# A change to a kernel

A Trainium2 kernel in raw Bass. Each change is traced through the code before it is run; then its result is given, and at the end why.

## The kernel

This version passes the check below. Parts that the changes do not touch are left out, as marked.

~~~python
from contextlib import ExitStack
import concourse.bass as bass
from concourse import mybir
F32 = mybir.dt.float32
BF16 = mybir.dt.bfloat16
I32 = mybir.dt.int32
ALU = mybir.AluOpType
ACT = mybir.ActivationFunctionType
AX = mybir.AxisListType
P = 128
HEADS = 8
GROUP = 8
SUB = GROUP // 2
STREAMS = 8
# ... lines 15 to 20 stand in the diff
RESET_AT = 400
NO_COL = 1 << 20
def layer_kernel(nc, x, src, dst, edge_bias, Wq, bq, Wk, bk, Wv, bv, Wo, bo, ln1_g, ln1_b,
                 ln2_g, ln2_b, W1, b1, W2, b2, out):
    L, C = x.shape
    E = src.shape[0]
    HID = W1.shape[1]
    D = C // HEADS
    NT = L // P
    KT = C // P
    HT = HID // P
    HI = L // LO
    COLS = E // P
    STEPS = COLS // STREAMS
    SPI = STEPS // NT
# ... lines 36 to 45 stand in the diff
    records = nc.dram_tensor("records", [NBLK * GROUP, REC], F32, kind="Internal").ap()
    row_info = nc.dram_tensor("row_info", [L, 4], F32, kind="Internal").ap()
    row_key = nc.dram_tensor("row_key", [L], F32, kind="Internal").ap()
    rows_ranked = nc.dram_tensor("rows_ranked", [L, 4], F32, kind="Internal").ap()
    n_groups = nc.dram_tensor("n_groups", [1, NT], I32, kind="Internal").ap()
    qx = nc.dram_tensor("qx", [L, 2 * C], F32, kind="Internal").ap()
    kv = nc.dram_tensor("kv", [L, 2 * C], F32, kind="Internal").ap()
    blocks = records.rearrange("(n g) r -> n (g r)", g=GROUP)
    with ExitStack() as ctx:
        def sb(name, shape, dt=F32):
            return ctx.enter_context(nc.sbuf_tensor(name, shape, dt))
        def sem(name):
            return ctx.enter_context(nc.semaphore(name))
        region_a = sb("region_a", [P, 2 * GROUP * 2 * C])
        KV = [region_a[:, h * GROUP * 2 * C:(h + 1) * GROUP * 2 * C].rearrange("p (s c) -> p s c", s=GROUP)
# ... lines 61 to 65 left out
        x_in = region_a[:, COLS * (HEADS + 6):COLS * (HEADS + 6) + C]
        region_b = sb("region_b", [P, KT * C + KT * HID + HT * C])
        Wqkv = region_b[:, 0:3 * KT * C].rearrange("p (w k n) -> p w k n", w=3, k=KT)
        keys_all = region_b[:, 3 * KT * C:3 * KT * C + L]
# ... lines 70 to 76 stand in the diff
            pos_c[0] += words
            return v
        srcb = [part(STREAMS * P) for _ in range(2)]
        hib = [part(STREAMS * P)[0:HI, :] for _ in range(2)]
# ... lines 81 to 83 left out
        table_sb = part(STREAMS * LO)[0:HI, :]
        qx_row, kv_row = part(2 * C), part(2 * C)
        z1, zT1 = part(C), part(C)
# ... lines 87 to 99 stand in the diff
        lo_oh = [sb(f"lo_oh{i}", [P, STREAMS, LO], BF16) for i in range(2)]
        rank_w = sb("rank_w", [P, STREAMS])
# ... lines 102 to 104 left out
        iota_f = sb("iota_f", [P, P])
        part_i = sb("part_i", [P, 1], I32)
        part_f = sb("part_f", [P, 1])
        ident = sb("ident", [P, P])
# ... lines 109 to 116 stand in the diff
        hist = sb("hist", [HI, STREAMS, LO])
        start_tab = sb("start_tab", [HI, STREAMS, LO])
# ... lines 119 to 142 left out
        b1_half = sb("b1_half", [P, HT])
        stats = sb("stats", [P, 6])
# ... lines 145 to 151 stand in the diff
        rec = [sb(f"rec{i}", [P, GROUP, REC]) for i in range(2)]
        sc = [sb(f"sc{i}", [P, GROUP + 1, HEADS]) for i in range(2)]
        pr = [sb(f"pr{i}", [P, GROUP + 1, HEADS]) for i in range(2)]
        m_run = sb("m_run", [P, HEADS])
        m_new = sb("m_new", [P, HEADS])
        l_run = sb("l_run", [P, HEADS])
        l_sum = sb("l_sum", [P, HEADS])
        l_inv = sb("l_inv", [P, HEADS])
        bank = [ctx.enter_context(nc.psum_tensor(f"bank{i}", [P, 512], F32)) for i in range(8)]
        count_ps = bank[0][0:HI, :]
# ... lines 162 to 168 stand in the diff
        names = """kv00 kv01 kv10 kv11 rec_loaded src_loaded edges_loaded weights_loaded consts_a pad_ready
            table_cleared keys_ready turned turned_sb turned_out onehots_free onehots_ready hist_done prefix_in
# ... lines 171 to 205 stand in the diff
            with eng.Else():
                tile(0)
        @block.sync
        def _(sp):
# ... lines 210 to 249 left out
            with sp.Fori(0, NT) as it:
# ... lines 251 to 263 left out
                sp.sem_inc(S["sp_held"], 1)
                sp.dma_start(qx[bass.ts(it, P), 0:C], qx_row[:, 0:C]).then_inc(S["qkv_out"], 16)
                sp.dma_start(kv[bass.ts(it, P), :], kv_row).then_inc(S["qkv_out"], 16)
            sp.wait_ge(S["x_out"], 16 * NT)
            sp.wait_ge(S["phase1_pe"], 1)
            sp.wait_ge(S["phase1_dve"], 1)
            sp.dma_start(Wo_sb, Wo.rearrange("(k p) n -> p k n", p=P)).then_inc(S["weights2"], 16)
            sp.dma_start(W1_sb, W1.rearrange("(k p) n -> p k n", p=P)).then_inc(S["weights2"], 16)
            sp.dma_start(W2_sb, W2.rearrange("(k p) n -> p k n", p=P)).then_inc(S["weights2"], 16)
# ... lines 273 to 279 stand in the diff
                sp.wait_ge(S["row_used"], t)
                sp.dma_start(row_w[:, :], rows_ranked[bass.ts(t, P), :]).then_inc(S["row_loaded"], 16)
        @block.gpsimd
        def _(pool):
            def hold(semaphore, value):
                pool.wait_ge(semaphore, value)
                pool.sem_inc(S["pool_held"], 1)
            pool.iota(iota_i[:, :], pattern=[[1, P]], base=0, channel_multiplier=0).then_inc(S["consts_a"], 1)
            pool.iota(part_i[:, :], pattern=[[0, 1]], base=0, channel_multiplier=1).then_inc(S["consts_a"], 1)
            pool.iota(rid_i[:, :], pattern=[[1, LO]], base=0, channel_multiplier=LO).then_inc(S["consts_a"], 1)
            pool.memset(pad_rec[:, :, 0:HEADS], PAD_BIAS).then_inc(S["pad_ready"], 1)
            pool.memset(pad_rec[:, :, HEADS:HEADS + 1].bitcast(I32), NO_COL).then_inc(S["pad_ready"], 1)
# ... lines 292 to 310 left out
            pool.wait_ge(S["qkv_out"], 32 * NT)
            pool.wait_ge(S["x_out"], 16 * NT)
# ... lines 313 to 315 left out
            groups = pool.alloc_register("pool_groups")
            n_rec = pool.alloc_register("pool_recs")
            n_idx = pool.alloc_register("pool_idx")
# ... lines 319 to 349 stand in the diff
                    hold(S["rec_loaded"], pool.snap(n_rec) * 16)
                    hold(S["quiet"], pool.snap(n_resets))
                    pool.drain()
                    pool.dma_reset(range(DMA_COUNTS[0].num, DMA_COUNTS[-1].num + 1))
                    pool.sem_clear(range(DMA_COUNTS[0].num, DMA_COUNTS[-1].num + 1))
                    pool.reg_mov(n_rec, 0)
                    pool.reg_mov(since, 0)
# ... lines 357 to 384 stand in the diff
                pool.wait_ge(S["out_ready"], i + 1)
                pool.indirect_dma_start(out, bass.IndirectOffsetOnAxis(ap=out_idx[:, 0:1], axis=0),
                                        out_w, None).then_inc(S["out_sent"], 16)
            hold(S["rec_loaded"], pool.snap(n_rec) * 16)
            pool.wait_ge(S["out_sent"], 16 * NT)
        @block.scalar
        def _(act):
            for i, to in enumerate((qx_row, kv_row)):
                for b0 in range(0, TB, 4):
                    w = min(4, TB - b0) * P
                    act.wait_ge(S["turned"], i * ((TB + 3) // 4) + b0 // 4 + 1)
                    last = act.copy(to[:, b0 * P:b0 * P + w], bank[2 * i + b0 // 4][:, 0:w])
# ... lines 397 to 401 left out
            with act.Fori(0, NT) as it:
# ... lines 403 to 420 left out
                for c in range(KT):
                    last = act.activation(zT1[:, c * P:(c + 1) * P], turn_ps[:, c * P:(c + 1) * P], ACT.Identity,
                                          bias=ln1_cols[:, 1, c:c + 1], scale=ln1_cols[:, 0, c:c + 1])
# ... lines 424 to 428 left out
                for w, to in enumerate((qx_row[:, 0:C], kv_row[:, 0:C], kv_row[:, C:2 * C])):
                    act.wait_ge(S["qkv_done"], it * 3 + w + 1)
                    act.activation(to, qkv_ps[w][:, :], ACT.Copy, scale=SCALE if w == 0 else 1.0).then_inc(S["qkv_sb"], 1)
            act.drain()
            act.mul(b1_half[:, :], b1_col[:, :], 0.5).then_inc(S["phase1_act"], 1)
            act.drain()
            act.wait_ge(S["ng_out"], 16)
# ... lines 436 to 442 stand in the diff
                act.wait_ge(S["scT_ready"], n + 1)
                act.copy(scT_sb, scT_ps).then_inc(S["scT_sb_ready"], 1)
# ... lines 445 to 476 stand in the diff
                                          bias=ln2_cols[:, 1, c:c + 1], scale=ln2_cols[:, 0, c:c + 1])
                last.then_inc(S["z2_sb"], 1)
            def hidden(k):
                act.wait_ge(S["h_done"], k)
                for c in range(HT):
                    ps = h_ps[c // 4][:, (c % 4) * P:(c % 4 + 1) * P]
# ... lines 483 to 518 stand in the diff
                dve.wait_ge(semaphore, value)
                dve.sem_inc(S["dve_held"], 1)
# ... lines 521 to 524 left out
            dve.memset(zeros_bf[:, :], 0.0)
            dve.memset(ones[:, :], 1.0)
# ... lines 527 to 537 stand in the diff
            dve.wait_ge(S["src_loaded"], 16)
            dve.tensor_copy(src_f, int_a)
            dve.tensor_scalar(int_b, int_a, LO.bit_length() - 1, None, ALU.arith_shift_right)
# ... lines 541 to 649 left out
            def reset():
                with dve.If(dve.snap(loads[0]) > RESET_AT):
                    dve.reg_add(n_resets, n_resets, 1)
                    dve.drain().then_inc(S["quiet"], 1)
                    hold(S["restarted"], dve.snap(n_resets))
                    for r in loads:
                        dve.reg_mov(r, 0)
            def heads(ap):
                return ap.rearrange("p (h d) -> p h d", h=HEADS)
            def products(h):
                n = dve.snap(n_prods)
                loaded = dve.snap(loads[h]) * (16 * SUB) + 16 * SUB
# ... lines 662 to 670 stand in the diff
                n = dve.snap(n_acc)
# ... lines 672 to 736 stand in the diff
                dve.drain()
# ... lines 738 to 766 stand in the diff
            for i, of in enumerate((src_f, hi_f)):
                for b in range(TB):
                    last = pe.transpose(bank[2 * i + b // 4][:, (b % 4) * P:(b % 4 + 1) * P], of[:, b * P:(b + 1) * P], ident[:, :])
                    if b % 4 == 3 or b == TB - 1:
                        last.then_inc(S["turned"], 1)
            pe.wait_ge(S["turned_sb"], 2)
            pe.matmul(count_ps, zeros_bf[:, 0:HI], zeros_bf[:, :], start=True, stop=True)
            pe.sem_inc(S["onehots_free"], 2)
            pe.sem_inc(S["srcb_used"], 2)
            def count(b):
                for s in range(STREAMS):
                    last = pe.matmul(count_ps[:, s * LO:(s + 1) * LO], hi_oh[b][:, s, :], lo_oh[b][:, s, :],
# ... lines 779 to 825 left out
            pe.wait_ge(S["qkv_done"], 3 * NT)
            pe.sem_inc(S["phase1_pe"], 1)
            pe.wait_ge(S["qkv_sb"], 3 * NT)
            pe.wait_ge(S["sel_free"], STEPS + 1)
            pe.wait_ge(S["weights2"], 48)
            pe.wait_ge(S["ng_out"], 16)
            groups = pe.alloc_register("pe_groups")
            n_scT = pe.alloc_register("pe_scT")
# ... lines 834 to 854 stand in the diff
                pe.wait_ge(S["vT_sb_ready"], n + 1)
                pe.wait_ge(S["acc_taken"], n)
                for c in range(KT):
# ... lines 858 to 884 stand in the diff
                pe.matmul(wo_ps[:, :], ident[:, :], x_w, start=False, stop=False)
                pe.wait_ge(S["att_sb"], k)
# ... lines 887 to 897 stand in the diff
                        last = pe.matmul(h_ps[m // 4][:, (m % 4) * P:(m % 4 + 1) * P], W1_sb[:, c, m * P:(m + 1) * P],
                                         z2T[:, c * P:(c + 1) * P], start=c == 0, stop=c == KT - 1)
                last.then_inc(S["h_done"], 1)
            def down(k):
                pe.wait_ge(S["s_ready"], k)
                pe.matmul(y_ps[:, :], ones[:, :], bias2[:, C:2 * C], start=True, stop=False)
                pe.matmul(y_ps[:, :], ident[:, :], s_w, start=False, stop=False)
                pe.wait_ge(S["h_ready"], k)
                for m in range(HT):
                    last = pe.matmul(y_ps[:, :], hT[:, m * P:(m + 1) * P], W2_sb[:, m, :], start=False, stop=m == HT - 1)
# ... lines 908 to 927 stand in the diff
    "Wq", "bq", "Wk", "bk", "Wv", "bv", "Wo", "bo", "ln1_g", "ln1_b", "ln2_g", "ln2_b", "W1", "b1", "W2", "b2")]
def kernel(**inputs):
# ... lines 930 to 944 left out
~~~

## The check

Each version is built for the chip and then run in the instruction-level simulator with its race detector on. The run must end, and the outputs must be finite and agree with the reference within bounds. A version can fail by a data race, a semaphore race, a deadlock, NaN or inf, wrong values, a read of memory that it has not written, or a refusal by the build. The simulator fills memory that was never written with NaN and refuses most reads of bytes that still belong to an earlier tile.

## Change 1, to the kernel above

~~~diff
--- before.py
+++ after.py
@@ -15,6 +15,8 @@
 REC = 12
 LO = 64
 EPS = 1e-5
+PAIRS = GROUP // 2
+PEEL = 5
 PAD_BIAS = -3.0e38
 FLOOR = -1.0e38
 TINY = 1.0e-30
@@ -36,10 +38,11 @@
     TB = COLS // P
     RPP = L // P
     NBLK = E // GROUP + 2 * L
-    SH = GROUP * HEADS
+    SH = SUB * HEADS
+    FOLD = P // SH
     PADN = 96
     SCALE = float(D) ** -0.5
-    assert 2 * SH == P
+    assert FOLD == 4 and D % FOLD == 0 and NT > 1
     assert SPI % 2 == 0 and SPI * NT == STEPS and (NBLK * GROUP) % (P * PADN) == 0
     srcT = nc.dram_tensor("srcT", [COLS, P], F32, kind="Internal").ap()
     hiT = nc.dram_tensor("hiT", [COLS, P], F32, kind="Internal").ap()
@@ -70,7 +73,7 @@
         Wo_sb = region_b[:, 0:KT * C].rearrange("p (k n) -> p k n", k=KT)
         W1_sb = region_b[:, KT * C:KT * C + KT * HID].rearrange("p (k n) -> p k n", k=KT)
         W2_sb = region_b[:, KT * C + KT * HID:].rearrange("p (k n) -> p k n", k=HT)
-        region_c = sb("region_c", [P, 13440])
+        region_c = sb("region_c", [P, 13568])
         pos_c = [0]
         def part(words):
             v = region_c[:, pos_c[0]:pos_c[0] + words]
@@ -87,13 +90,13 @@
         greater = part(L // 2).bitcast(BF16)
         used_sort = pos_c[0]
         pos_c[0] = 0
-        q_w, x_w, stage = part(C), part(C), part(2 * C)
+        q_w, x_w, row_qx = part(C), part(C), part(2 * C)
         acc, att, attT = part(C), part(C), part(C)
         s_w, z2, z2T, out_w = part(C), part(C), part(C), part(C)
         th, hb, hT = part(HID), part(HID), part(HID)
         prods = part(GROUP * C).rearrange("p (s c) -> p s c", s=GROUP)
-        scT_sb, vT_sb = part(P), part(C)
-        assert max(used_sort, pos_c[0]) <= 13440
+        scT_sb, vT_sb = part(2 * P), part(C)
+        assert max(used_sort, pos_c[0]) <= 13568
         pad_rec = sb("pad_rec", [P, PADN, REC])
         rec_w = [sb(f"rec_w{i}", [P, STREAMS, REC]) for i in range(2)]
         hi_oh = [sb(f"hi_oh{i}", [P, STREAMS, HI], BF16) for i in range(2)]
@@ -109,8 +112,8 @@
         tri = sb("tri", [P, P])
         triT = sb("triT", [P, P])
         fold = sb("fold", [P, SH])
-        part_half = sb("part_half", [P, 1])
-        half_i = sb("half_i", [P, 1], I32)
+        quarter_f = sb("quarter_f", [P, 1])
+        quarter_i = sb("quarter_i", [P, 1], I32)
         ones = sb("ones", [1, P])
         zeros_bf = sb("zeros_bf", [P, STREAMS * LO], BF16)
         eps_t = sb("eps_t", [P, 1])
@@ -145,7 +148,7 @@
         mv = sb("mv", [P, 2])
         std = sb("std", [P, 1])
         rstd = sb("rstd", [P, 1])
-        perm = sb("perm", [P, NT + 1])
+        perm = sb("perm", [P, NT + 2])
         row_w = sb("row_w", [P, 4])
         idx = [sb(f"idx{i}", [P, 1], I32) for i in range(2)]
         out_idx = sb("out_idx", [P, 1], I32)
@@ -162,7 +165,7 @@
         sel_ps = [bank[1], bank[6]]
         turn_ps = bank[2]
         qkv_ps = bank[3:6]
-        scT_ps, sc_ps = bank[0][:, 0:P], bank[4][:, 0:SH]
+        scT_ps, sc_ps = bank[0][:, 0:2 * P], bank[4][:, 0:2 * SH]
         vT_ps, acc_ps = bank[1], bank[7]
         wo_ps = y_ps = bank[3]
         h_ps = bank[5:7]
@@ -171,35 +174,34 @@
             prefix_out info_ready info_out keys_loaded srcb0 srcb1 srcb_used hit_ready g_done sel_free oh1_ready
             counted1 table_ready pos_ready rec_ready scat0 scat1 x_loaded stats1 std1 z1_ready z1_turned z1_sb x_out
             qkv_done qkv_sb qkv_out rank_ready ranked ranked_loaded ng_ready ng_out phase1_dve phase1_act
-            phase1_pe weights2 row_loaded row_used stage_loaded q_ready x_ready idx_set bias_used prods_ready scT_ready
-            scT_sb_ready sc_summed sc_ready p_ready v_dve v_act y_taken summed0 summed1 vT_sb_ready acc_ready acc_taken
+            phase1_pe weights2 row_loaded row_used qx_loaded x_ready idx_set bias_used prods_ready scT_ready
+            scT_sb_ready sc_summed sc_ready p_ready v_dve v_act y_taken summed vT_sb_ready acc_ready acc_taken
             att_ready att_turned
             att_sb wo_done z2_ready z2_turned z2_sb h_done h_act h_ready y_done out_ready out_sent consts_c
-            q_used s_ready quiet restarted pool_held dve_held sp_held stats_end stats_mid std_end std_mid""".split()
+            s_ready quiet restarted pool_held dve_held sp_held stats_end stats_mid std_end std_mid""".split()
         S = {n: sem(n) for n in names}
         SRCB = [S["srcb0"], S["srcb1"]]
         SCAT = [S["scat0"], S["scat1"]]
         DMA_COUNTS = [S[n] for n in ("kv00", "kv01", "kv10", "kv11", "rec_loaded")]
         KVS = [[S["kv00"], S["kv01"]], [S["kv10"], S["kv11"]]]
-        SUMMED = [S["summed0"], S["summed1"]]
         block = ctx.enter_context(nc.Block())
         def load_count(eng, t):
             return eng.value_load(n_groups[0:1, bass.ds(t, 1)], min_val=1, max_val=NBLK)
-        def tile_groups(eng, n, f, body, between=None, after=None, reset=None):
-            body(f, first=True, more=n > 1, at_reset=False)
-            if between:
-                between()
-            with eng.If(n > 1):
-                body(1 - f, first=False, more=n > 2, at_reset=True)
-            if after:
-                after()
-            with eng.If(n > 2):
-                with eng.Fori(1, (n + 1) // 2) as i:
+        def tile_groups(eng, n, f, body, alone, reset=None):
+            body(f, 0)
+            for g in range(1, PEEL):
+                with eng.If(n > g):
+                    body((f + g) % 2, g)
+                with eng.Else():
+                    alone(g)
+            assert PEEL % 2
+            with eng.If(n > PEEL):
+                with eng.Fori(PEEL // 2, n // 2) as i:
                     if reset:
                         reset()
-                    body(f, first=False, more=n > i * 2 + 1, at_reset=False)
-                    with eng.If(n > i * 2 + 1):
-                        body(1 - f, first=False, more=n > i * 2 + 2, at_reset=True)
+                    body(1 - f, PEEL)
+                    with eng.If(n > i * 2 + 2):
+                        body(f, PEEL)
         def by_half(eng, groups, tile):
             with eng.If(eng.snap(groups) % 2 > 0):
                 tile(1)
@@ -273,7 +275,7 @@
             sp.wait_ge(S["ranked"], 16 * RPP)
             sp.dma_start(ranked_sb[:, :, :], rows_ranked.rearrange("(t p) w -> t p w", p=P)).then_inc(S["ranked_loaded"], 16)
             with nc.allow_non_contiguous_dma(reason="one word a row"):
-                sp.dma_start(perm[:, 1:], rows_ranked[:, 0:1].rearrange("(t p) w -> p (t w)", p=P)).then_inc(S["ranked_loaded"], 16)
+                sp.dma_start(perm[:, 2:], rows_ranked[:, 0:1].rearrange("(t p) w -> p (t w)", p=P)).then_inc(S["ranked_loaded"], 16)
                 sp.wait_ge(S["ng_ready"], 1)
                 sp.dma_start(n_groups.rearrange("a t -> t a"), ng_i[:, :]).then_inc(S["ng_out"], 16)
             with sp.Fori(0, NT) as t:
@@ -319,31 +321,42 @@
             n_out = pool.alloc_register("pool_outs")
             since = pool.alloc_register("pool_since")
             n_resets = pool.alloc_register("pool_resets")
-            for r in (groups, n_rec, n_idx, n_out, since, n_resets):
+            n_tiles = pool.alloc_register("pool_tiles")
+            for r in (n_tiles, groups, n_rec, n_idx, n_out, since, n_resets):
                 pool.reg_mov(r, 0)
             def load_records(h):
                 pool.reg_add(n_rec, n_rec, 1)
                 pool.indirect_dma_start(rec[h][:, :, :].rearrange("p s r -> p (s r)"), None, blocks,
                                         bass.IndirectOffsetOnAxis(ap=idx[h][:, 0:1], axis=0)).then_inc(S["rec_loaded"], 16)
-            def body(h, first, more, at_reset):
+            def send():
+                with pool.If(pool.snap(n_tiles) > 2):
+                    hold(S["out_ready"], pool.snap(n_out) + 1)
+                    pool.reg_add(n_out, n_out, 1)
+                    pool.indirect_dma_start(out, bass.IndirectOffsetOnAxis(ap=out_idx[:, 0:1], axis=0),
+                                            out_w, None).then_inc(S["out_sent"], 16)
+            def body(h, stage):
                 g = pool.snap(groups)
                 k = pool.snap(n_idx)
                 hold(S["rec_loaded"], pool.snap(n_rec) * 16)
-                for a in range(2):
-                    hold(SUMMED[a], g)
-                    for s in range(a * SUB, (a + 1) * SUB):
-                        pool.indirect_dma_start(KV[h][:, s, :], None, kv,
-                                                bass.IndirectOffsetOnAxis(ap=rec[h][:, s, HEADS:HEADS + 1].bitcast(I32), axis=0),
-                                                bounds_check=L - 1, oob_is_err=False).then_inc(KVS[h][a], 16)
+                for s in range(GROUP):
+                    if s % 2 == 0:
+                        hold(S["summed"], g * PAIRS + s // 2 + 1)
+                    pool.indirect_dma_start(KV[h][:, s, :], None, kv,
+                                            bass.IndirectOffsetOnAxis(ap=rec[h][:, s, HEADS:HEADS + 1].bitcast(I32), axis=0),
+                                            bounds_check=L - 1, oob_is_err=False).then_inc(KVS[h][s // SUB], 16)
                 pool.reg_add(groups, groups, 1)
                 if h == 0:
                     pool.reg_add(since, since, 1)
-                with pool.If(more):
-                    pool.tensor_scalar(idx[1 - h][:, :], idx[h][:, :], 1.0, row_w[:, 2:3], ALU.add, ALU.min).then_inc(S["idx_set"], 1)
-                    pool.reg_add(n_idx, n_idx, 1)
-                    hold(S["idx_set"], k + 1)
-                    hold(S["bias_used"], g + 1)
-                    load_records(1 - h)
+                pool.tensor_scalar(idx[1 - h][:, :], idx[h][:, :], 1.0, row_w[:, 2:3], ALU.add, ALU.min).then_inc(S["idx_set"], 1)
+                pool.reg_add(n_idx, n_idx, 1)
+                hold(S["idx_set"], k + 1)
+                hold(S["bias_used"], g + 1)
+                load_records(1 - h)
+                if stage == PEEL - 2:
+                    send()
+            def alone(stage):
+                if stage == PEEL - 2:
+                    send()
             def reset():
                 with pool.If(pool.snap(since) > RESET_AT):
                     pool.reg_add(n_resets, n_resets, 1)
@@ -357,28 +370,24 @@
                     pool.drain().then_inc(S["restarted"], 1)
             with pool.Fori(0, NT) as t:
                 n = load_count(pool, t)
+                pool.reg_add(n_tiles, n_tiles, 1)
                 hold(S["row_loaded"], t * 16 + 16)
                 hold(S["x_ready"], t)
-                pool.indirect_dma_start(stage, None, qx,
-                                        bass.IndirectOffsetOnAxis(ap=row_w[:, 0:1].bitcast(I32), axis=0)).then_inc(S["stage_loaded"], 16)
+                pool.indirect_dma_start(row_qx, None, qx,
+                                        bass.IndirectOffsetOnAxis(ap=row_w[:, 0:1].bitcast(I32), axis=0)).then_inc(S["qx_loaded"], 16)
                 def first_records(f):
                     k = pool.snap(n_idx)
                     pool.tensor_copy(idx[f][:, :], row_w[:, 1:2].bitcast(I32)).then_inc(S["idx_set"], 1)
                     pool.reg_add(n_idx, n_idx, 1)
                     hold(S["idx_set"], k + 1)
+                    hold(S["rec_loaded"], pool.snap(n_rec) * 16)
                     hold(S["bias_used"], pool.snap(groups))
                     load_records(f)
-                def send():
-                    with pool.If(t > 1):
-                        hold(S["out_ready"], pool.snap(n_out) + 1)
-                        pool.reg_add(n_out, n_out, 1)
-                        pool.indirect_dma_start(out, bass.IndirectOffsetOnAxis(ap=out_idx[:, 0:1], axis=0),
-                                                out_w, None).then_inc(S["out_sent"], 16)
                 def tile(f):
                     first_records(f)
-                    tile_groups(pool, n, f, body, between=send, reset=reset)
+                    tile_groups(pool, n, f, body, alone, reset)
                 by_half(pool, groups, tile)
-                hold(S["stage_loaded"], t * 16 + 16)
+                hold(S["qx_loaded"], t * 16 + 16)
                 hold(S["idx_set"], pool.snap(n_idx))
                 pool.engine_nop().then_inc(S["row_used"], 1)
             for i in range(max(NT - 2, 0), NT):
@@ -436,7 +445,8 @@
             groups = act.alloc_register("act_groups")
             n_scT = act.alloc_register("act_scT")
             n_vT = act.alloc_register("act_vT")
-            for r in (groups, n_scT, n_vT):
+            n_end = act.alloc_register("act_end")
+            for r in (groups, n_scT, n_vT, n_end):
                 act.reg_mov(r, 0)
             def take_scT():
                 n = act.snap(n_scT)
@@ -445,32 +455,17 @@
                 act.reg_add(n_scT, n_scT, 1)
             def take_vT():
                 n = act.snap(n_vT)
-                act.wait_ge(SUMMED[1], n + 2)
+                act.wait_ge(S["summed"], n * PAIRS + 3 * PAIRS)
                 act.wait_ge(S["acc_ready"], n)
                 act.copy(vT_sb, vT_ps[:, :]).then_inc(S["vT_sb_ready"], 1)
                 act.reg_add(n_vT, n_vT, 1)
-            def body(h, first, more, at_reset):
-                g = act.snap(groups)
-                if not first:
-                    take_vT()
-                act.wait_ge(S["sc_ready"], g + 1)
-                act.activation(pr[h][:, :, :], sc[h][:, :, :], ACT.Exp).then_inc(S["p_ready"], 1)
-                act.drain()
-                for s in range(SUB, GROUP):
-                    for hd in range(HEADS):
-                        v = KV[h][:, s, C + hd * D:C + (hd + 1) * D]
-                        last = act.activation(v, v, ACT.Copy, scale=pr[h][:, s, hd:hd + 1])
-                    if s == SUB:
-                        with act.If(more):
-                            take_scT()
-                last.then_inc(S["v_act"], 1)
-                act.reg_add(groups, groups, 1)
             def turn_att(k):
                 act.wait_ge(S["att_turned"], k)
                 act.copy(attT, turn_ps[:, :]).then_inc(S["att_sb"], 1)
+            def std_of(stats_sem, std_sem, k):
+                act.wait_ge(stats_sem, k)
+                act.activation(std[:, :], mv[:, 1:2], ACT.Sqrt, bias=eps_t[:, :]).then_inc(std_sem, 1)
             def turn_z2(k):
-                act.wait_ge(S["stats_mid"], k)
-                act.activation(std[:, :], mv[:, 1:2], ACT.Sqrt, bias=eps_t[:, :]).then_inc(S["std_mid"], 1)
                 act.wait_ge(S["z2_turned"], k)
                 for c in range(KT):
                     last = act.activation(z2T[:, c * P:(c + 1) * P], turn_ps[:, c * P:(c + 1) * P], ACT.Identity,
@@ -483,36 +478,60 @@
                     act.activation(th[:, c * P:(c + 1) * P], ps, ACT.Tanh, bias=b1_half[:, c:c + 1], scale=0.5)
                     last = act.activation(hb[:, c * P:(c + 1) * P], ps, ACT.Identity, bias=b1_half[:, c:c + 1], scale=0.5)
                 last.then_inc(S["h_act"], 1)
-            def final(k):
-                act.wait_ge(S["stats_end"], k)
-                act.activation(std[:, :], mv[:, 1:2], ACT.Sqrt, bias=eps_t[:, :]).then_inc(S["std_end"], 1)
             with act.Fori(0, NT) as t:
                 n = load_count(act, t)
-                act.wait_ge(S["stage_loaded"], t * 16 + 16)
-                act.wait_ge(S["q_used"], t)
-                act.copy(q_w, stage[:, 0:C]).then_inc(S["q_ready"], 1)
-                with act.If(t > 0):
-                    take_vT()
-                take_scT()
-                with act.If(t > 0):
-                    turn_att(t)
-                def between():
-                    with act.If(t > 0):
-                        turn_z2(t)
-                    act.wait_ge(S["wo_done"], t)
-                    act.wait_ge(S["s_ready"], t)
-                    act.copy(x_w, stage[:, C:2 * C]).then_inc(S["x_ready"], 1)
-                def after():
-                    with act.If(t > 0):
-                        hidden(t)
-                by_half(act, groups, lambda f: tile_groups(act, n, f, body, between, after))
-                with act.If(t > 0):
-                    final(t)
+                def norms(stage):
+                    if stage == 0:
+                        with act.If(t > 1):
+                            std_of(S["stats_end"], S["std_end"], act.snap(n_end))
+                        act.reg_add(n_end, n_end, 1)
+                    if stage == 2:
+                        with act.If(t > 0):
+                            std_of(S["stats_mid"], S["std_mid"], t)
+                def tail(stage):
+                    if stage == 0:
+                        with act.If(t > 0):
+                            turn_att(t)
+                    if stage == 2:
+                        with act.If(t > 0):
+                            turn_z2(t)
+                        act.wait_ge(S["wo_done"], t)
+                        act.wait_ge(S["s_ready"], t)
+                        act.copy(x_w, row_qx[:, C:2 * C]).then_inc(S["x_ready"], 1)
+                    if stage == 3:
+                        with act.If(t > 0):
+                            hidden(t)
+                def alone(stage):
+                    norms(stage)
+                    tail(stage)
+                def body(h, stage):
+                    g = act.snap(groups)
+                    take_scT()
+                    if stage == 0:
+                        with act.If(t > 0):
+                            take_vT()
+                    else:
+                        take_vT()
+                    norms(stage)
+                    act.wait_ge(S["sc_ready"], g + 1)
+                    act.activation(pr[h][:, :, :], sc[h][:, :, :], ACT.Exp).then_inc(S["p_ready"], 1)
+                    act.drain()
+                    for s in range(SUB, GROUP):
+                        for hd in range(HEADS):
+                            v = KV[h][:, s, C + hd * D:C + (hd + 1) * D]
+                            last = act.activation(v, v, ACT.Copy, scale=pr[h][:, s, hd:hd + 1])
+                        if s % 2:
+                            last.then_inc(S["v_act"], 1)
+                    act.reg_add(groups, groups, 1)
+                    tail(stage)
+                by_half(act, groups, lambda f: tile_groups(act, n, f, body, alone))
+            std_of(S["stats_end"], S["std_end"], NT - 1)
             take_vT()
             turn_att(NT)
+            std_of(S["stats_mid"], S["std_mid"], NT)
             turn_z2(NT)
             hidden(NT)
-            final(NT)
+            std_of(S["stats_end"], S["std_end"], NT)
         @block.vector
         def _(dve):
             def hold(semaphore, value):
@@ -527,11 +546,11 @@
             dve.memset(ones_lo[:, :], 1.0)
             dve.memset(eps_t[:, :], EPS)
             dve.drain()
-            dve.tensor_scalar(half_i[:, :], part_i[:, :], 1, None, ALU.arith_shift_right)
-            dve.drain()
-            dve.tensor_copy(part_half[:, :], half_i[:, :])
-            dve.drain()
-            dve.tensor_scalar(fold[:, :], iota_f[:, 0:SH], part_half[:, 0:1], None, ALU.is_equal)
+            dve.tensor_scalar(quarter_i[:, :], part_i[:, :], FOLD.bit_length() - 1, None, ALU.arith_shift_right)
+            dve.drain()
+            dve.tensor_copy(quarter_f[:, :], quarter_i[:, :])
+            dve.drain()
+            dve.tensor_scalar(fold[:, :], iota_f[:, 0:SH], quarter_f[:, 0:1], None, ALU.is_equal)
             dve.tensor_scalar(ident[:, :], iota_f[:, :], part_f[:, 0:1], None, ALU.is_equal)
             dve.tensor_scalar(tri[:, :], iota_f[:, :], part_f[:, 0:1], None, ALU.is_lt)
             dve.tensor_scalar(triT[:, :], iota_f[:, :], part_f[:, 0:1], None, ALU.is_gt)
@@ -662,9 +681,8 @@
                 dve.wait_ge(S["scT_ready"], n)
                 for a in range(2):
                     dve.wait_ge(KVS[h][a], loaded)
-                    last = dve.tensor_tensor(prods[:, a * SUB:(a + 1) * SUB, :], KV[h][:, a * SUB:(a + 1) * SUB, 0:C],
-                                             q_w.unsqueeze(1).broadcast_to([P, SUB, C]), ALU.mult)
-                last.then_inc(S["prods_ready"], 1)
+                    dve.tensor_tensor(prods[:, a * SUB:(a + 1) * SUB, :], KV[h][:, a * SUB:(a + 1) * SUB, 0:C],
+                                      q_w.unsqueeze(1).broadcast_to([P, SUB, C]), ALU.mult).then_inc(S["prods_ready"], 1)
                 dve.reg_add(n_prods, n_prods, 1)
                 dve.reg_add(loads[h], loads[h], 1)
             def add_sum():
@@ -672,65 +690,41 @@
                 dve.wait_ge(S["acc_ready"], n + 1)
                 dve.tensor_tensor(acc, acc, acc_ps[:, :], ALU.add).then_inc(S["acc_taken"], 1)
                 dve.reg_add(n_acc, n_acc, 1)
-            def body(h, first, more, at_reset):
-                g = dve.snap(groups)
-                with dve.If(more):
-                    if at_reset:
-                        reset()
-                    products(1 - h)
-                s_all = sc[h][:, 0:GROUP, :]
-                dve.wait_ge(S["sc_summed"], g + 1)
-                dve.tensor_tensor(s_all, sc_ps.rearrange("p (s h) -> p s h", s=GROUP), rec[h][:, :, 0:HEADS], ALU.add).then_inc(S["bias_used"], 1)
-                dve.drain()
-                dve.tensor_reduce(m_new[:, :], s_all.rearrange("p s h -> p h s"), AX.X, ALU.max)
-                dve.drain()
-                dve.tensor_tensor(m_new[:, :], m_new[:, :], m_run[:, :], ALU.max)
-                dve.drain()
-                dve.tensor_tensor(s_all, s_all, m_new[:, :].unsqueeze(1).broadcast_to([P, GROUP, HEADS]), ALU.subtract)
-                dve.tensor_tensor(sc[h][:, GROUP, :], m_run[:, :], m_new[:, :], ALU.subtract).then_inc(S["sc_ready"], 1)
-                dve.drain()
-                dve.tensor_copy(m_run[:, :], m_new[:, :])
-                if not first:
-                    add_sum()
-                dve.wait_ge(S["p_ready"], g + 1)
-                part_kv = KV[h][:, 0:SUB, C:2 * C].rearrange("p s (h d) -> p s h d", h=HEADS)
-                dve.tensor_tensor(part_kv, part_kv,
-                                  pr[h][:, 0:SUB, :].unsqueeze(3).broadcast_to([P, SUB, HEADS, D]),
-                                  ALU.mult).then_inc(S["v_dve"], 1)
-                dve.tensor_reduce(l_sum[:, :], pr[h][:, 0:GROUP, :].rearrange("p s h -> p h s"), AX.X, ALU.add)
-                dve.tensor_tensor(l_run[:, :], l_run[:, :], pr[h][:, GROUP, :], ALU.mult)
-                dve.drain()
-                dve.tensor_tensor(l_run[:, :], l_run[:, :], l_sum[:, :], ALU.add)
+            def scale_acc(h):
                 dve.tensor_tensor(heads(acc), heads(acc), pr[h][:, GROUP, :].unsqueeze(2).broadcast_to([P, HEADS, D]), ALU.mult)
                 dve.drain()
-                dve.reg_add(groups, groups, 1)
-            def norm_parts(stats_sem, std_sem, k):
+            def statistics(ps, stats_sem):
+                dve.bn_stats(stats[:, :], ps)
                 dve.drain()
                 dve.bn_aggr(mv[:, :], stats[:, :]).then_inc(stats_sem, 1)
-                dve.wait_ge(std_sem, k)
+            def residual_stats(k):
+                dve.wait_ge(S["wo_done"], k)
+                statistics(wo_ps[:, :], S["stats_mid"])
+            def residual(k):
+                dve.wait_ge(S["std_mid"], k)
                 dve.reciprocal(rstd[:, :], std[:, :])
+                dve.wait_ge(S["x_ready"], k)
                 dve.drain()
-            def residual(k):
-                dve.wait_ge(S["wo_done"], k)
-                dve.wait_ge(S["x_ready"], k)
-                dve.bn_stats(stats[:, :], wo_ps[:, :])
-                norm_parts(S["stats_mid"], S["std_mid"], k)
                 dve.tensor_scalar(z2, wo_ps[:, :], mv[:, 0:1], rstd[:, 0:1], ALU.subtract, ALU.mult).then_inc(S["z2_ready"], 1)
                 dve.tensor_tensor(s_w, wo_ps[:, :], x_w, ALU.add).then_inc(S["s_ready"], 1)
             def silu(k):
                 dve.wait_ge(S["h_act"], k)
                 dve.scalar_tensor_tensor(hT, th, 1.0, hb, ALU.add, ALU.mult).then_inc(S["h_ready"], 1)
-            def last_norm(k):
-                dve.wait_ge(S["y_done"], k)
-                dve.bn_stats(stats[:, :], y_ps[:, :])
-                norm_parts(S["stats_end"], S["std_end"], k)
+            def last_stats():
+                dve.wait_ge(S["y_done"], dve.snap(n_out) + 1)
+                statistics(y_ps[:, :], S["stats_end"])
+            def last_norm(column):
+                dve.wait_ge(S["std_end"], dve.snap(n_out) + 1)
+                dve.reciprocal(rstd[:, :], std[:, :])
                 dve.wait_ge(S["out_sent"], dve.snap(n_out) * 16)
                 dve.reg_add(n_out, n_out, 1)
-                dve.tensor_copy(out_idx[:, :], perm[:, bass.ds(k, 1)].bitcast(I32))
+                dve.drain()
+                dve.tensor_copy(out_idx[:, :], perm[:, column].bitcast(I32))
                 dve.tensor_scalar(out_w, y_ps[:, :], mv[:, 0:1], rstd[:, 0:1], ALU.subtract, ALU.mult).then_inc(S["y_taken"], 1)
                 dve.drain().then_inc(S["out_ready"], 1)
             def finish():
                 add_sum()
+                dve.drain()
                 dve.tensor_scalar(l_inv[:, :], l_run[:, :], TINY, None, ALU.max)
                 dve.drain()
                 dve.reciprocal(l_inv[:, :], l_inv[:, :])
@@ -738,29 +732,83 @@
                 dve.tensor_tensor(heads(att), heads(acc), l_inv[:, :].unsqueeze(2).broadcast_to([P, HEADS, D]), ALU.mult).then_inc(S["att_ready"], 1)
             with dve.Fori(0, NT) as t:
                 n = load_count(dve, t)
-                hold(S["q_ready"], t + 1)
-                by_half(dve, groups, products)
-                with dve.If(t > 0):
-                    finish()
+                hold(S["qx_loaded"], t * 16 + 16)
+                dve.tensor_copy(q_w, row_qx[:, 0:C])
                 dve.drain()
-                dve.memset(m_run[:, :], FLOOR)
-                dve.memset(l_run[:, :], 0.0)
-                dve.memset(acc, 0.0)
-                dve.drain()
-                def between():
-                    with dve.If(t > 0):
-                        residual(t)
-                def after():
-                    with dve.If(t > 0):
-                        silu(t)
-                by_half(dve, groups, lambda f: tile_groups(dve, n, f, body, between, after))
-                dve.drain().then_inc(S["q_used"], 1)
-                with dve.If(t > 0):
-                    last_norm(t)
+                def gap(stage):
+                    if stage == 0:
+                        with dve.If(t > 1):
+                            last_stats()
+                    if stage == 2:
+                        with dve.If(t > 0):
+                            residual_stats(t)
+                    if stage == 4:
+                        with dve.If(t > 0):
+                            silu(t)
+                def tail(stage):
+                    if stage == 0:
+                        with dve.If(t > 1):
+                            last_norm(bass.ds(t, 1))
+                    if stage == 2:
+                        with dve.If(t > 0):
+                            residual(t)
+                def alone(stage):
+                    gap(stage)
+                    tail(stage)
+                def body(h, stage):
+                    g = dve.snap(groups)
+                    products(h)
+                    if stage > 1:
+                        add_sum()
+                        dve.drain()
+                    if stage > 0:
+                        scale_acc(1 - h)
+                    gap(stage)
+                    if stage == 0:
+                        dve.memset(m_run[:, :], FLOOR)
+                    s_all = sc[h][:, 0:GROUP, :]
+                    dve.wait_ge(S["sc_summed"], g + 1)
+                    dve.tensor_tensor(s_all, sc_ps.rearrange("p (s h) -> p s h", s=GROUP), rec[h][:, :, 0:HEADS], ALU.add).then_inc(S["bias_used"], 1)
+                    dve.drain()
+                    dve.tensor_reduce(m_new[:, :], s_all.rearrange("p s h -> p h s"), AX.X, ALU.max)
+                    dve.drain()
+                    dve.tensor_tensor(m_new[:, :], m_new[:, :], m_run[:, :], ALU.max)
+                    dve.drain()
+                    dve.tensor_tensor(s_all, s_all, m_new[:, :].unsqueeze(1).broadcast_to([P, GROUP, HEADS]), ALU.subtract)
+                    dve.tensor_tensor(sc[h][:, GROUP, :], m_run[:, :], m_new[:, :], ALU.subtract).then_inc(S["sc_ready"], 1)
+                    dve.drain()
+                    dve.tensor_copy(m_run[:, :], m_new[:, :])
+                    dve.wait_ge(S["p_ready"], g + 1)
+                    part_kv = KV[h][:, 0:SUB, C:2 * C].rearrange("p s (h d) -> p s h d", h=HEADS)
+                    dve.tensor_tensor(part_kv, part_kv,
+                                      pr[h][:, 0:SUB, :].unsqueeze(3).broadcast_to([P, SUB, HEADS, D]),
+                                      ALU.mult).then_inc(S["v_dve"], 1)
+                    tail(stage)
+                    if stage == 0:
+                        with dve.If(t > 0):
+                            finish()
+                        dve.drain()
+                        dve.memset(l_run[:, :], 0.0)
+                        dve.memset(acc, 0.0)
+                    dve.tensor_reduce(l_sum[:, :], pr[h][:, 0:GROUP, :].rearrange("p s h -> p h s"), AX.X, ALU.add)
+                    dve.drain()
+                    dve.tensor_tensor(l_run[:, :], l_run[:, :], pr[h][:, GROUP, :], ALU.mult)
+                    dve.drain()
+                    dve.tensor_tensor(l_run[:, :], l_run[:, :], l_sum[:, :], ALU.add)
+                    dve.reg_add(groups, groups, 1)
+                by_half(dve, groups, lambda f: tile_groups(dve, n, f, body, alone, reset))
+                with dve.If(n > 1):
+                    add_sum()
+                    dve.drain()
+                by_half(dve, groups, lambda f: scale_acc(1 - f))
+            last_stats()
+            last_norm(slice(NT, NT + 1))
             finish()
+            residual_stats(NT)
             residual(NT)
             silu(NT)
-            last_norm(NT)
+            last_stats()
+            last_norm(slice(NT + 1, NT + 2))
         @block.tensor
         def _(pe):
             pe.wait_ge(S["keys_ready"], 1)
@@ -834,21 +882,25 @@
             n_acc = pe.alloc_register("pe_acc")
             for r in (groups, n_scT, n_acc):
                 pe.reg_mov(r, 0)
-            for a in range(2):
-                pe.sem_inc(SUMMED[a], 1)
+            pe.sem_inc(S["summed"], 2 * PAIRS)
             pe.sem_inc(S["bias_used"], 1)
             pe.sem_inc(S["y_taken"], 1)
-            prod_cols = prods.rearrange("p s (h j i) -> p i (s h) j", h=HEADS, j=2)
-            def sum_d():
+            prod_cols = prods.rearrange("p s (h j i) -> p i (s h) j", h=HEADS, j=FOLD)
+            def sum_d(a):
                 n = pe.snap(n_scT)
-                pe.wait_ge(S["prods_ready"], n + 1)
-                for i in range(D // 2):
-                    last = pe.matmul(scT_ps, prod_cols[:, i], ident[:, :], start=i == 0, stop=i == D // 2 - 1,
-                                     is_transpose=True)
-                last.then_inc(S["scT_ready"], 1)
+                pe.wait_ge(S["prods_ready"], n * 2 + a + 1)
+                for i in range(D // FOLD):
+                    last = pe.matmul(scT_ps[:, a * P:(a + 1) * P], prod_cols[:, i, a * SH:(a + 1) * SH], ident[:, :],
+                                     start=i == 0, stop=i == D // FOLD - 1, is_transpose=True)
+                if a == 1:
+                    last.then_inc(S["scT_ready"], 1)
+            def turn_scores():
+                n = pe.snap(n_scT)
                 pe.wait_ge(S["sc_ready"], n)
                 pe.wait_ge(S["scT_sb_ready"], n + 1)
-                pe.matmul(sc_ps, scT_sb, fold[:, :], start=True, stop=True).then_inc(S["sc_summed"], 1)
+                for a in range(2):
+                    last = pe.matmul(sc_ps[:, a * SH:(a + 1) * SH], scT_sb[:, a * P:(a + 1) * P], fold[:, :], start=True, stop=True)
+                last.then_inc(S["sc_summed"], 1)
                 pe.reg_add(n_scT, n_scT, 1)
             def turn_sum():
                 n = pe.snap(n_acc)
@@ -858,27 +910,29 @@
                     last = pe.transpose(acc_ps[:, c * P:(c + 1) * P], vT_sb[:, c * P:(c + 1) * P], ident[:, :])
                 last.then_inc(S["acc_ready"], 1)
                 pe.reg_add(n_acc, n_acc, 1)
-            def body(h, first, more, at_reset):
+            def sum_v(h, pair):
                 g = pe.snap(groups)
-                if not first:
-                    turn_sum()
-                with pe.If(more):
-                    sum_d()
-                pe.wait_ge(S["vT_sb_ready"], g)
-                for a in range(2):
-                    pe.wait_ge(S["v_act"] if a else S["v_dve"], g + 1)
-                    for s in range(a * SUB, (a + 1) * SUB):
-                        for c in range(KT):
-                            last = pe.matmul(vT_ps[:, c * P:(c + 1) * P], KV[h][:, s, C + c * P:C + (c + 1) * P], ident[:, :],
-                                             start=s == 0 and c == 0, stop=s == GROUP - 1, is_transpose=True,
-                                             skip_group_check=True)
-                    last.then_inc(SUMMED[a], 1)
+                if pair == 0:
+                    pe.wait_ge(S["vT_sb_ready"], g)
+                    pe.wait_ge(S["v_dve"], g + 1)
+                if pair >= PAIRS // 2:
+                    pe.wait_ge(S["v_act"], g * (PAIRS // 2) + pair - PAIRS // 2 + 1)
+                for s in (2 * pair, 2 * pair + 1):
+                    for c in range(KT):
+                        last = pe.matmul(vT_ps[:, c * P:(c + 1) * P], KV[h][:, s, C + c * P:C + (c + 1) * P], ident[:, :],
+                                         start=s == 0 and c == 0, stop=s == GROUP - 1, is_transpose=True,
+                                         skip_group_check=True)
+                last.then_inc(S["summed"], 1)
+            def last_pair(h):
+                sum_v(h, PAIRS - 1)
                 pe.reg_add(groups, groups, 1)
-            def out_proj(k):
+                turn_sum()
+            def turn_att(k):
                 pe.wait_ge(S["att_ready"], k)
                 for c in range(KT):
                     last = pe.transpose(turn_ps[:, c * P:(c + 1) * P], att[:, c * P:(c + 1) * P], ident[:, :])
                 last.then_inc(S["att_turned"], 1)
+            def out_proj(k):
                 pe.wait_ge(S["y_taken"], k)
                 pe.matmul(wo_ps[:, :], ones[:, :], bias2[:, 0:C], start=True, stop=False)
                 pe.wait_ge(S["x_ready"], k)
@@ -887,11 +941,12 @@
                 for c in range(KT):
                     last = pe.matmul(wo_ps[:, :], attT[:, c * P:(c + 1) * P], Wo_sb[:, c, :], start=False, stop=c == KT - 1)
                 last.then_inc(S["wo_done"], 1)
-            def up(k):
+            def turn_z2(k):
                 pe.wait_ge(S["z2_ready"], k)
                 for c in range(KT):
                     last = pe.transpose(turn_ps[:, c * P:(c + 1) * P], z2[:, c * P:(c + 1) * P], ident[:, :])
                 last.then_inc(S["z2_turned"], 1)
+            def up(k):
                 pe.wait_ge(S["z2_sb"], k)
                 for m in range(HT):
                     for c in range(KT):
@@ -908,20 +963,35 @@
                 last.then_inc(S["y_done"], 1)
             with pe.Fori(0, NT) as t:
                 n = load_count(pe, t)
-                with pe.If(t > 0):
-                    turn_sum()
-                sum_d()
-                with pe.If(t > 0):
-                    out_proj(t)
-                def between():
+                def alone(stage):
                     with pe.If(t > 0):
-                        up(t)
-                def after():
-                    with pe.If(t > 0):
-                        down(t)
-                by_half(pe, groups, lambda f: tile_groups(pe, n, f, body, between, after))
-            turn_sum()
+                        (turn_att, out_proj, turn_z2, up, down)[stage](t)
+                def body(h, stage):
+                    sum_d(0)
+                    if stage == 0:
+                        with pe.If(t > 0):
+                            sum_v(1 - h, PAIRS - 2)
+                    else:
+                        sum_v(1 - h, PAIRS - 2)
+                    sum_d(1)
+                    turn_scores()
+                    if stage == 0:
+                        with pe.If(t > 0):
+                            last_pair(1 - h)
+                    else:
+                        last_pair(1 - h)
+                    for pair in range(PAIRS // 2):
+                        sum_v(h, pair)
+                    if stage < PEEL:
+                        alone(stage)
+                by_half(pe, n_scT, lambda f: tile_groups(pe, n, f, body, alone))
+            def rest(h):
+                sum_v(h, PAIRS - 2)
+                last_pair(h)
+            by_half(pe, groups, rest)
+            turn_att(NT)
             out_proj(NT)
+            turn_z2(NT)
             up(NT)
             down(NT)
 _INS = ["x", "src", "dst", "edge_attr_8"] + ["L0_gnn_" + n for n in (
~~~

### Trace

1. The hunks, in order.
 - Constants: `PAIRS`=4, `PEEL`=5, `SH`=32, `FOLD`=4. `region_c` goes from 13440 to 13568 words, `stage` becomes `row_qx`, `scT_sb` has 2P words.
 - `quarter_f/quarter_i` replace `part_half/half_i`. `perm` has NT+2 columns, loaded from column 2. `scT_ps` is 256 columns of bank 0, `sc_ps` is 64 columns of bank 4.
 - Semaphores: one `summed` replaces `summed0/1`, `qx_loaded` replaces `stage_loaded`, and `q_ready` and `q_used` are dropped.
 - `tile_groups`: five peeled stages with `alone(g)` for missing groups, then a loop of pairs.
 - Pool: gathers held per pair, unconditional prefetch of the next record, `send` at stage 3.
 - ACT: new counter `n_end`, with `norms`, `tail` and `body` by stage.
 - DVE: `fold` by quarters, accumulator scaling deferred by a group, last norm deferred by a tile.
 - PE: `sum_d` in halves, `sum_v` in pairs, the post-attention phases one per stage.

2. Space. The second layout with C=512 and HID=1024 is 11C + 3·HID + 8C + 2P + C = 5632+3072+4096+256+512 = 13568 words, equal to the new assert. The old sum was 13440, so these sizes fit the passing code. Growth is 512 bytes a partition, plus 4 in `perm`, less `fold`'s 128. The SBUF total cannot be formed, and the growth is small.

3. Scores. Is the fold right? `prod_cols` is [P, i, (s h), j] with j=4 and 32 (s h) entries per half, so each transpose yields 128 rows, row = sh·4+j. `fold` selects column p>>2, so rows 4q..4q+3 sum into column q. Half 0 lands in `sc_ps` columns 0..31 and half 1 in 32..63. Each `start=True` in bank 4 clears bits but keeps data, and half 0 is complete by then. In bank 0 the same holds: half 1 starts after half 0's last transpose. This closes.

4. `prods`. DVE waits `scT_ready` ≥ n before writing and increments `prods_ready` twice a group. PE waits n·2+a+1. Group 0: 1, 2; group 1: 3, 4. PE also holds `scT_sb_ready` ≥ n+1 before leaving group n, so bank 0 is free for the next group.

5. KV slots. `summed` starts at 8. Pool's pair p of group g waits 4g+p+1, which means that pair of group g-2 is done (8+4(g-2)+p+1). PE issues pairs 0, 1 in body g and pairs 2, 3 in body g+1, with `groups` raised inside `last_pair`, so the order of increments is pairs 0,1,2,3. ACT's `take_vT` waits 4n+12 = 8+4(n+1), all of group n. `v_act` rises twice a group and PE waits 2g+1, 2g+2. The parity of `n_scT` picks the half for group G, while the final `rest` uses `groups` = total-1, the last half. All agree.

6. Accumulator. At stage g≥2 DVE adds sum g-2, then scales by group g-1's factor. Stage 1 scales a zeroed `acc`. After the loop, n>1 adds sum n-2 and `scale_acc(1 - f)` uses the last group. The next tile's `finish` adds sum n-1. With n=1 there is one scale and one later add. Each `acc_ready` is consumed once, and `pr[1-h]` is overwritten only after the following `sc_ready`. This closes.

7. Pool's prefetch. The last body of a tile always runs `load_records(1 - h)`, reading `idx[1-h]`. The next tile's `first_records(f)` has f = 1-h and does `pool.tensor_copy(idx[f]...)` before `hold(S["rec_loaded"], ...)`. Does the copy overwrite indices of a DMA in flight? `rec[f]` itself is protected by that hold. `idx[f]` is protected only if the descriptor generation has read it by then. The Trainium skill's GPSIMD engine page says that consecutive Pool instructions are no barrier between Q7 cores. Between the two stand only `row_loaded`, `x_ready` and the `qx` gather, none of which waits for that load. A possible race, depending on how long the offset read counts as open; it stays open.

8. Output counting. At tile t>1, stage 0, DVE runs `last_stats()`, which waits `y_done` ≥ n_out+1. At t=2, n_out=0, and PE's `down(1)` at t=1 stage 4 supplied 1. `statistics` then increments `stats_end` to 1. `last_norm` reads `perm` column t, that is tile t-2, which is correct. `y_taken` is 1+(t-1)=t, as `out_proj(t)` needs. Pool sends NT-2 outputs in the loop and two after it, matching.

9. ACT's side of that norm. Does `n_end` give the same count?
 - It starts at 0: `for r in (groups, n_scT, n_vT, n_end): act.reg_mov(r, 0)`.
 - In `norms(0)`, `with act.If(t > 1): std_of(S["stats_end"], S["std_end"], act.snap(n_end))` comes first, and `act.reg_add(n_end, n_end, 1)` stands outside the If.
 - `norms(0)` runs once a tile, in `body(f, 0)`. At t=0, n_end goes 0 to 1 with no wait. At t=1 it goes 1 to 2 with no wait. At t=2 the snapshot is 2.
 - The wait is therefore `stats_end` ≥ 2, while DVE has supplied 1 increment at t=2.
 - After the loop DVE has made NT-2 increments plus one, and ACT there waits NT-1, confirming that the count at tile t is t-1 and not t.

10. Could a second `stats_end` come anyway? Only `last_stats()` increments it in the printed code, once a tile from t=2. The old `norm_parts` started from zero with `final(1)` waiting for 1, so no initial increment fits. After the first, DVE at t=2 goes on through the scores, increments `sc_ready`, then blocks on `dve.wait_ge(S["p_ready"], g + 1)`. ACT supplies `p_ready` only after `norms(stage)`. The next `last_stats()` is at t=3, behind that wait. ACT and DVE wait on each other for ever, PE stops on `att_ready`, and Pool stops behind them.

11. Does t=2 occur? The shapes' L is not printed. `assert ... NT > 1` allows NT=2, in which case the branch is never taken. The size of `region_b` (10240 words against 3·KT·C + L = 6144 + L) leaves room for L in the thousands, and the machinery of `HI = L // LO` and a ranked permutation over tiles points to many tiles. NT>2 is very probable.

12. Remaining places. `row_qx` is refilled only after `x_ready` t. ACT issues that after reading the x half and after a `sc_ready` that follows DVE's `q_w` copy. `std_mid` is counted with t directly: `stats_mid` is t at tile t, and NT at the end. `out_w` is guarded by `out_sent`.

13. Weighing. The wait at tile 2 is unsatisfiable on every schedule once NT>2. The `idx[f]` overwrite at the turn from tile 0 to tile 1 would come earlier, but rests on how the offset read of an indirect DMA is tracked. The likely outcome is a hang: ACT waits for `stats_end` 2 and DVE for `p_ready`.

Verdict before the run: it deadlocks (chance of passing: 5 in 100).

### Result

The version failed with a data race.

~~~text
RaceCondition: Single-core race (core 0)
WRITE(idx1) without proper synchronization with prior op READ(idx1) that updates rec_loaded to 128, but this WRITE only waited on rec_loaded >= 112.
Prior Instruction I-1673 :  PL DMACopy out=[dt.float32@rec1_set:[[96, 128], [1, 96]]] in=[dt.float32@records_set:[[96, 24576], [1, 96]], dt.int32@idx1_set:[[1, 128], [1, 1]], R[Pool_last_index_1671]] queue=qPoolDynamic mode=Copy oob_is_err=True cce_op=AluOpType.bypass single_packet=False ant_dge_precooked=False  update:S[rec_loaded]+=16
Current Instruction I-510 :  PL TensorCopy out=[dt.int32@idx1_set:[[1, 128], [1, 1]]] in=[dt.int32@row_w_set+1:[[4, 128], [1, 1]]]  update:S[idx_set]++1
~~~

## Trying a fix

Step 7 left this race open: `first_records` copies into `idx[1]` after waiting only `rec_loaded` >= 112, while I-1673, which raises it to 128, reads `idx1`. The wait must precede the copy. Steps 9 and 10 add a later fault: ACT's `n_end` is one too high.

~~~diff
--- before.py
+++ after.py
@@ -378,8 +378,8 @@
                 def first_records(f):
                     k = pool.snap(n_idx)
+                    hold(S["rec_loaded"], pool.snap(n_rec) * 16)
                     pool.tensor_copy(idx[f][:, :], row_w[:, 1:2].bitcast(I32)).then_inc(S["idx_set"], 1)
                     pool.reg_add(n_idx, n_idx, 1)
                     hold(S["idx_set"], k + 1)
-                    hold(S["rec_loaded"], pool.snap(n_rec) * 16)
                     hold(S["bias_used"], pool.snap(groups))
                     load_records(f)
@@ -484,6 +484,6 @@
                     if stage == 0:
                         with act.If(t > 1):
-                            std_of(S["stats_end"], S["std_end"], act.snap(n_end))
-                        act.reg_add(n_end, n_end, 1)
+                            std_of(S["stats_end"], S["std_end"], act.snap(n_end) + 1)
+                            act.reg_add(n_end, n_end, 1)
                     if stage == 2:
                         with act.If(t > 0):
~~~

The moved wait covers every issued record load, so the unused prefetch has read `idx[f]` before the copy; it depends on nothing later, so it adds no cycle. ACT now waits for `stats_end` 1 at tile 2 and t-1 at tile t, matching DVE's increments and the NT-1 wait after the loop. The other printed counts close on a recount. The remaining risk is a race or an aliasing that the early stop hid, so passing is likely. Chance of passing: 80 in 100.

The patched version passed the check.

The run confirms that the version now passes; it was not run on a chip. For the check, the moved hold cures the fault and leaves the unconditional prefetch in place. It gives up only the overlap of the index copy and its `idx_set` wait with the outstanding record load. The `n_end` hunk rests on the printed counts: no run tested it alone, and no run showed the hang.

## Why change 1 failed

By the message, an indirect DMA's offset read lasts until its own increment. Before the change, `pool.If(more)` left no load outstanding at a tile's end. The Trainium skill (GPSIMD engine) says consecutive Pool instructions do not hold the Q7 cores together, so the overlap may be real; it does no harm to the result, since the leftover record is unused and reloaded after the hold. For the counter: the count that ACT awaits at a tile must equal the `stats_end` increments that DVE has made by then.

On a chip. Only the checker objects to this; by the code and the pages no harm to the result on a chip follows (not run).

The trace in hindsight. Step 7 found the exact pair, then left it: "A possible race, depending on how long the offset read counts as open; it stays open." Step 13 ranked it below a later hang. The printed code shows the discipline: `body` holds `rec_loaded` for all `n_rec` loads before `tensor_scalar` writes `idx[1 - h]`. The pair can meet at the turn from tile 0 to tile 1, before the hang of steps 9 and 10 can arise at tile 2. Step 7's list of what stands between the two is also short: the holds on `qx_loaded` and `idx_set` and the `row_used` increment at the tile's end stand there too, but none of them waits for that load.

That second fault stands by the printed arithmetic for NT > 2, but no run showed it. The patched version does not have it, since its wait is `n_end` + 1 and `reg_add` stands inside the If after it, which gives 1 at t=2. Step 10 misnames one stop in that hang: PE would stop on `pe.wait_ge(S["v_dve"], g + 1)` in `sum_v(h, 0)`, which comes before `turn_att` and its wait on `att_ready`, because DVE increments `v_dve` only after `p_ready`.

To carry over. When a prefetch becomes unconditional, take the load left over at the end of a tile and check that the next write of its offset tile waits for that load's full count; treat an indirect DMA's offsets as read until its semaphore arrives.
